# Packing of pair rows into z blocks, and the semaphore that releases a finished block to the scalar engine

A Trainium2 kernel in raw Bass, reviewed for correctness before it was run.

## The reference

~~~python
import numpy as np
import jax
import jax.numpy as jnp
def _softmax(x, axis=-1):
    return jax.nn.softmax(x, axis=axis)
def _gelu(x):
    return jax.nn.gelu(x, approximate=True)
def _silu(x):
    return jax.nn.silu(x)
def _sigmoid(x):
    return jax.nn.sigmoid(x)
def _layernorm(x, axis=-1, eps=1e-05):
    m = jnp.mean(x, axis=axis, keepdims=True)
    v = jnp.var(x, axis=axis, keepdims=True)
    return (x - m) / jnp.sqrt(v + eps)
def _scatter_add(tgt, idx, src, axis=0):
    return tgt.at[idx].add(src)
def _segment_sum(src, seg, n):
    return jax.ops.segment_sum(src, seg, n)
kernel_name = 'mk_dlrm_tower_d1_rec_r8_2623c5'
def setup_inputs(seed: int=0):
    np.random.seed(seed)
    _w = jnp.asarray
    def _rec_inputs():
        import jax
        import jax.numpy as jnp
        _tk = jax.random.key(seed)
        dense_ctx = jax.random.normal(jax.random.fold_in(_tk, 190), (512, 16), jnp.float32)
        ids = jnp.stack([jax.random.randint(jax.random.fold_in(_tk, 200 + f), (512,), 0, v, jnp.int32) for f, v in enumerate([125000, 12500, 1000, 1000, 1000, 125000, 1250, 12500, 1250, 12500, 12500, 125000, 1000, 12500, 1250, 12500, 1250, 1000, 1250, 1250, 1250, 1250, 1250, 1250, 1000, 1250, 12500, 1000, 1000, 1000, 1250, 1250, 1000, 1000, 1000, 1000, 1000, 1000, 1250, 1250])], axis=1)
        tbl_0 = 0.05 * jax.random.normal(jax.random.fold_in(_tk, 500 + 0), (125000, 64), jnp.float32)
        tbl_1 = 0.05 * jax.random.normal(jax.random.fold_in(_tk, 500 + 1), (12500, 64), jnp.float32)
        tbl_2 = 0.05 * jax.random.normal(jax.random.fold_in(_tk, 500 + 2), (1000, 64), jnp.float32)
        tbl_3 = 0.05 * jax.random.normal(jax.random.fold_in(_tk, 500 + 3), (1000, 64), jnp.float32)
        tbl_4 = 0.05 * jax.random.normal(jax.random.fold_in(_tk, 500 + 4), (1000, 64), jnp.float32)
        tbl_5 = 0.05 * jax.random.normal(jax.random.fold_in(_tk, 500 + 5), (125000, 64), jnp.float32)
        tbl_6 = 0.05 * jax.random.normal(jax.random.fold_in(_tk, 500 + 6), (1250, 64), jnp.float32)
        tbl_7 = 0.05 * jax.random.normal(jax.random.fold_in(_tk, 500 + 7), (12500, 64), jnp.float32)
        tbl_8 = 0.05 * jax.random.normal(jax.random.fold_in(_tk, 500 + 8), (1250, 64), jnp.float32)
        tbl_9 = 0.05 * jax.random.normal(jax.random.fold_in(_tk, 500 + 9), (12500, 64), jnp.float32)
        tbl_10 = 0.05 * jax.random.normal(jax.random.fold_in(_tk, 500 + 10), (12500, 64), jnp.float32)
        tbl_11 = 0.05 * jax.random.normal(jax.random.fold_in(_tk, 500 + 11), (125000, 64), jnp.float32)
        tbl_12 = 0.05 * jax.random.normal(jax.random.fold_in(_tk, 500 + 12), (1000, 64), jnp.float32)
        tbl_13 = 0.05 * jax.random.normal(jax.random.fold_in(_tk, 500 + 13), (12500, 64), jnp.float32)
        tbl_14 = 0.05 * jax.random.normal(jax.random.fold_in(_tk, 500 + 14), (1250, 64), jnp.float32)
        tbl_15 = 0.05 * jax.random.normal(jax.random.fold_in(_tk, 500 + 15), (12500, 64), jnp.float32)
        tbl_16 = 0.05 * jax.random.normal(jax.random.fold_in(_tk, 500 + 16), (1250, 64), jnp.float32)
        tbl_17 = 0.05 * jax.random.normal(jax.random.fold_in(_tk, 500 + 17), (1000, 64), jnp.float32)
        tbl_18 = 0.05 * jax.random.normal(jax.random.fold_in(_tk, 500 + 18), (1250, 64), jnp.float32)
        tbl_19 = 0.05 * jax.random.normal(jax.random.fold_in(_tk, 500 + 19), (1250, 64), jnp.float32)
        tbl_20 = 0.05 * jax.random.normal(jax.random.fold_in(_tk, 500 + 20), (1250, 64), jnp.float32)
        tbl_21 = 0.05 * jax.random.normal(jax.random.fold_in(_tk, 500 + 21), (1250, 64), jnp.float32)
        tbl_22 = 0.05 * jax.random.normal(jax.random.fold_in(_tk, 500 + 22), (1250, 64), jnp.float32)
        tbl_23 = 0.05 * jax.random.normal(jax.random.fold_in(_tk, 500 + 23), (1250, 64), jnp.float32)
        tbl_24 = 0.05 * jax.random.normal(jax.random.fold_in(_tk, 500 + 24), (1000, 64), jnp.float32)
        tbl_25 = 0.05 * jax.random.normal(jax.random.fold_in(_tk, 500 + 25), (1250, 64), jnp.float32)
        tbl_26 = 0.05 * jax.random.normal(jax.random.fold_in(_tk, 500 + 26), (12500, 64), jnp.float32)
        tbl_27 = 0.05 * jax.random.normal(jax.random.fold_in(_tk, 500 + 27), (1000, 64), jnp.float32)
        tbl_28 = 0.05 * jax.random.normal(jax.random.fold_in(_tk, 500 + 28), (1000, 64), jnp.float32)
        tbl_29 = 0.05 * jax.random.normal(jax.random.fold_in(_tk, 500 + 29), (1000, 64), jnp.float32)
        tbl_30 = 0.05 * jax.random.normal(jax.random.fold_in(_tk, 500 + 30), (1250, 64), jnp.float32)
        tbl_31 = 0.05 * jax.random.normal(jax.random.fold_in(_tk, 500 + 31), (1250, 64), jnp.float32)
        tbl_32 = 0.05 * jax.random.normal(jax.random.fold_in(_tk, 500 + 32), (1000, 64), jnp.float32)
        tbl_33 = 0.05 * jax.random.normal(jax.random.fold_in(_tk, 500 + 33), (1000, 64), jnp.float32)
        tbl_34 = 0.05 * jax.random.normal(jax.random.fold_in(_tk, 500 + 34), (1000, 64), jnp.float32)
        tbl_35 = 0.05 * jax.random.normal(jax.random.fold_in(_tk, 500 + 35), (1000, 64), jnp.float32)
        tbl_36 = 0.05 * jax.random.normal(jax.random.fold_in(_tk, 500 + 36), (1000, 64), jnp.float32)
        tbl_37 = 0.05 * jax.random.normal(jax.random.fold_in(_tk, 500 + 37), (1000, 64), jnp.float32)
        tbl_38 = 0.05 * jax.random.normal(jax.random.fold_in(_tk, 500 + 38), (1250, 64), jnp.float32)
        tbl_39 = 0.05 * jax.random.normal(jax.random.fold_in(_tk, 500 + 39), (1250, 64), jnp.float32)
        _rk = jax.random.fold_in(_tk, 7)
        W_top1 = 0.0354441 * jax.random.normal(jax.random.fold_in(_tk, 801), (796, 512), jnp.float32)
        W_top2 = 0.0441942 * jax.random.normal(jax.random.fold_in(_tk, 802), (512, 256), jnp.float32)
        W_top3 = 0.0625 * jax.random.normal(jax.random.fold_in(_tk, 803), (256, 1), jnp.float32)
        b_top1 = jnp.zeros((512,), jnp.float32)
        b_top2 = jnp.zeros((256,), jnp.float32)
        return (dense_ctx, ids, tbl_0, tbl_1, tbl_2, tbl_3, tbl_4, tbl_5, tbl_6, tbl_7, tbl_8, tbl_9, tbl_10, tbl_11, tbl_12, tbl_13, tbl_14, tbl_15, tbl_16, tbl_17, tbl_18, tbl_19, tbl_20, tbl_21, tbl_22, tbl_23, tbl_24, tbl_25, tbl_26, tbl_27, tbl_28, tbl_29, tbl_30, tbl_31, tbl_32, tbl_33, tbl_34, tbl_35, tbl_36, tbl_37, tbl_38, tbl_39, W_top1, b_top1, W_top2, b_top2, W_top3)
    dense_ctx, ids, tbl_0, tbl_1, tbl_2, tbl_3, tbl_4, tbl_5, tbl_6, tbl_7, tbl_8, tbl_9, tbl_10, tbl_11, tbl_12, tbl_13, tbl_14, tbl_15, tbl_16, tbl_17, tbl_18, tbl_19, tbl_20, tbl_21, tbl_22, tbl_23, tbl_24, tbl_25, tbl_26, tbl_27, tbl_28, tbl_29, tbl_30, tbl_31, tbl_32, tbl_33, tbl_34, tbl_35, tbl_36, tbl_37, tbl_38, tbl_39, W_top1, b_top1, W_top2, b_top2, W_top3 = _rec_inputs()
    def _L0_rec_setup():
        import jax, jax.numpy as jnp
        import numpy as np
        def _pair_indices(num_fields):
            i_idx, j_idx = np.triu_indices(num_fields, k=1)
            return (jnp.asarray(i_idx), jnp.asarray(j_idx))
        key = jax.random.key(seed)
        k1, k2 = jax.random.split(key)
        B, F, D = (256, 40, 64)
        P = F * (F - 1) // 2
        x = jax.random.normal(k1, (B, F, D), dtype=jnp.float32)
        W = jax.random.normal(k2, (P, D, D), dtype=jnp.float32) * (1.0 / np.sqrt(D))
        return {'x': x, 'W': W}
    _L0_rec_all = _L0_rec_setup()
    _L0_rec_in = {k: v for k, v in _L0_rec_all.items() if k in ('W',)}
    del _L0_rec_all
    return {'dense_ctx': dense_ctx, 'ids': ids, 'tbl_0': tbl_0, 'tbl_1': tbl_1, 'tbl_2': tbl_2, 'tbl_3': tbl_3, 'tbl_4': tbl_4, 'tbl_5': tbl_5, 'tbl_6': tbl_6, 'tbl_7': tbl_7, 'tbl_8': tbl_8, 'tbl_9': tbl_9, 'tbl_10': tbl_10, 'tbl_11': tbl_11, 'tbl_12': tbl_12, 'tbl_13': tbl_13, 'tbl_14': tbl_14, 'tbl_15': tbl_15, 'tbl_16': tbl_16, 'tbl_17': tbl_17, 'tbl_18': tbl_18, 'tbl_19': tbl_19, 'tbl_20': tbl_20, 'tbl_21': tbl_21, 'tbl_22': tbl_22, 'tbl_23': tbl_23, 'tbl_24': tbl_24, 'tbl_25': tbl_25, 'tbl_26': tbl_26, 'tbl_27': tbl_27, 'tbl_28': tbl_28, 'tbl_29': tbl_29, 'tbl_30': tbl_30, 'tbl_31': tbl_31, 'tbl_32': tbl_32, 'tbl_33': tbl_33, 'tbl_34': tbl_34, 'tbl_35': tbl_35, 'tbl_36': tbl_36, 'tbl_37': tbl_37, 'tbl_38': tbl_38, 'tbl_39': tbl_39, 'W_top1': W_top1, 'b_top1': b_top1, 'W_top2': W_top2, 'b_top2': b_top2, 'W_top3': W_top3, 'L0_rec_W': _L0_rec_in['W']}
def reference(dense_ctx, ids, tbl_0, tbl_1, tbl_2, tbl_3, tbl_4, tbl_5, tbl_6, tbl_7, tbl_8, tbl_9, tbl_10, tbl_11, tbl_12, tbl_13, tbl_14, tbl_15, tbl_16, tbl_17, tbl_18, tbl_19, tbl_20, tbl_21, tbl_22, tbl_23, tbl_24, tbl_25, tbl_26, tbl_27, tbl_28, tbl_29, tbl_30, tbl_31, tbl_32, tbl_33, tbl_34, tbl_35, tbl_36, tbl_37, tbl_38, tbl_39, W_top1, b_top1, W_top2, b_top2, W_top3, L0_rec_W):
    import jax
    import jax.numpy as jnp
    def _L0_rec_ref(x, W):
        import jax, jax.numpy as jnp
        import numpy as np
        def _pair_indices(num_fields):
            i_idx, j_idx = np.triu_indices(num_fields, k=1)
            return (jnp.asarray(i_idx), jnp.asarray(j_idx))
        B, F, D = x.shape
        i_idx, j_idx = _pair_indices(F)
        vi = x[:, i_idx, :]
        vj = x[:, j_idx, :]
        viW = jnp.einsum('bpd,pde->bpe', vi, W)
        out = jnp.einsum('bpe,bpe->bp', viW, vj)
        return out
    e = jnp.stack([tbl_0[ids[:, 0]], tbl_1[ids[:, 1]], tbl_2[ids[:, 2]], tbl_3[ids[:, 3]], tbl_4[ids[:, 4]], tbl_5[ids[:, 5]], tbl_6[ids[:, 6]], tbl_7[ids[:, 7]], tbl_8[ids[:, 8]], tbl_9[ids[:, 9]], tbl_10[ids[:, 10]], tbl_11[ids[:, 11]], tbl_12[ids[:, 12]], tbl_13[ids[:, 13]], tbl_14[ids[:, 14]], tbl_15[ids[:, 15]], tbl_16[ids[:, 16]], tbl_17[ids[:, 17]], tbl_18[ids[:, 18]], tbl_19[ids[:, 19]], tbl_20[ids[:, 20]], tbl_21[ids[:, 21]], tbl_22[ids[:, 22]], tbl_23[ids[:, 23]], tbl_24[ids[:, 24]], tbl_25[ids[:, 25]], tbl_26[ids[:, 26]], tbl_27[ids[:, 27]], tbl_28[ids[:, 28]], tbl_29[ids[:, 29]], tbl_30[ids[:, 30]], tbl_31[ids[:, 31]], tbl_32[ids[:, 32]], tbl_33[ids[:, 33]], tbl_34[ids[:, 34]], tbl_35[ids[:, 35]], tbl_36[ids[:, 36]], tbl_37[ids[:, 37]], tbl_38[ids[:, 38]], tbl_39[ids[:, 39]]], axis=1)
    z = _L0_rec_ref(e, L0_rec_W)
    z = z.reshape(z.shape[0], -1)
    h = jnp.concatenate([z, dense_ctx], axis=1)
    h = jnp.maximum(h @ W_top1 + b_top1, 0.0)
    h = jnp.maximum(h @ W_top2 + b_top2, 0.0)
    y = h @ W_top3
    return y
_drawn_inputs = setup_inputs
def setup_inputs(seed=0):
    import zlib
    import numpy as np
    out = dict(_drawn_inputs(seed))
    spreads = {'b_top1': (0.0, 0.1), 'b_top2': (0.0, 0.1)}
    factors = {}
    for name, (base, spread) in spreads.items():
        noise = np.random.default_rng([zlib.crc32(name.encode()), seed]).standard_normal(out[name].shape)
        drawn = base * np.exp(spread * noise) if base else spread * noise
        out[name] = jnp.asarray(drawn.astype(out[name].dtype))
    for name, factor in factors.items():
        out[name] = (out[name] * factor).astype(out[name].dtype)
    return out
~~~

## The kernel before

This version passed the check below.

~~~python
from contextlib import ExitStack
import concourse.bass as bass
from concourse import mybir
F32 = mybir.dt.float32
F32R = mybir.dt.float32r
I32 = mybir.dt.int32
ALU = mybir.AluOpType
ACT = mybir.ActivationFunctionType
ROWS = 128
BANK = 512
FIELDS = 40
DIM = 64
BATCH = 512
DENSE = 16
BATCH_TILES = BATCH // ROWS
FIELD_PAIRS = FIELDS // 2
PAIRS = FIELDS * (FIELDS - 1) // 2
GROUP_SIZES = [4] * 6 + [8] * 2
ROUND = 4
QUAD = 32
GATHER_SLOTS = 4
RAW_SLOTS = 6
SPLIT_SLOTS = 4
Y_SLOTS = 3
P_SLOTS = 4
def pair_index(i, j):
    return i * FIELDS - i * (i + 1) // 2 + (j - i - 1)
class Plan:
    def __init__(self):
        self.tiles = []
        self.group_start = []
        a = 0
        for size in GROUP_SIZES:
            self.group_start.append(len(self.tiles) // ROUND)
            for i in range(a + size - 1):
                first = max(a, i + 1) // 2 * 2
                self.tiles += [(i, j) for j in range(first, a + size, 2)]
            a += size
        assert a == FIELDS and len(self.tiles) % ROUND == 0
        self.rounds = len(self.tiles) // ROUND
        self.halves = 2 * self.rounds
        self.group_start.append(self.rounds)
        self.rows = []
        block, fill, quad = 0, [0, 0, 0, QUAD], 0
        self.blocks = [[None] * ROWS]
        for q in range(DENSE):
            self.blocks[0][3 * QUAD + q] = PAIRS + q
        for i, j in self.tiles:
            n = 1 if i == j else 2
            free = [(quad + s) % 4 for s in range(4) if fill[(quad + s) % 4] + n <= QUAD]
            if not free:
                block, fill = block + 1, [0] * 4
                self.blocks.append([None] * ROWS)
                free = [quad]
            quad = free[0]
            row = fill[quad]
            self.rows.append((block, quad, row))
            for s in range(n):
                at = j + 1 if n == 1 else j + s
                self.blocks[block][quad * QUAD + row + s] = pair_index(i, at)
            fill[quad] += n
            quad = (quad + 1) % 4
        assert all(fill), "every quadrant of the last block must be written"
        self.block_last_half = [
            max(t for t in range(len(self.tiles)) if self.rows[t][0] == b) // 2 for b in range(len(self.blocks))
        ]
        self.split_round = []
        k = 0
        for g, size in enumerate(GROUP_SIZES):
            before = self.group_start[g] - (self.group_start[g - 1] if g else 0)
            m = size // 2
            for s in range(m):
                lead = 1 + (m - 1 - s) * min(3, before // m)
                self.split_round.append(max(0, self.group_start[g] - lead))
                k += 1
    def weight_runs(self, r):
        runs = []
        for s, (i, j) in enumerate(self.tiles[ROUND * r:ROUND * r + ROUND]):
            for e in range(2):
                p = max(0, pair_index(i, j + 1) - 1 + e)
                slot = 2 * s + e
                if runs and runs[-1][0] + runs[-1][1] == p:
                    runs[-1][1] += 1
                else:
                    runs.append([p, 1, slot])
        return runs
    def ops_of_half(self, h):
        (i0, j0), (i1, j1) = self.tiles[2 * h:2 * h + 2]
        return [(0, 2)] if j1 == j0 + 2 else [(0, 1), (1, 1)]
    def splits_on_pool(self, r):
        return r % 4 == 3 if r < 50 else r % 8 != 7
def dlrm_tower(nc, dense_ctx, ids, tables, W_top1, b_top1, W_top2, b_top2, W_top3, W, identity, selectors,
               w1_rows, out):
    plan = Plan()
    H1 = W_top1.shape[1]
    H2 = W_top2.shape[1]
    M1, M2 = H1 // ROWS, H2 // ROWS
    NBLK = len(plan.blocks)
    with ExitStack() as ctx:
        def sb(name, shape, dt=F32):
            return ctx.enter_context(nc.sbuf_tensor(name, shape, dt))
        def psum(name, shape):
            return ctx.enter_context(nc.psum_tensor(name, shape, F32))
        def sem(name):
            return ctx.enter_context(nc.semaphore(name))
        ids_sb = sb("ids_sb", [ROWS, BATCH_TILES, FIELDS], I32)
        w1_rows_sb = sb("w1_rows_sb", [ROWS, NBLK], I32)
        ident = sb("ident", [ROWS, ROWS])
        select = sb("select", [ROWS, 2, 2 * QUAD])
        dense = sb("dense", [ROWS, BATCH_TILES, QUAD])
        gathered = sb("gathered", [ROWS, GATHER_SLOTS, BATCH_TILES, 2 * DIM])
        x_full = sb("x_full", [ROWS, FIELD_PAIRS, BATCH])
        x_split = sb("x_split", [ROWS, FIELDS, BATCH], F32R)
        w_raw = sb("w_raw", [ROWS, RAW_SLOTS, 2 * ROUND, DIM])
        w_hi = sb("w_hi", [ROWS, SPLIT_SLOTS, ROUND * ROWS], F32R)
        w_lo = sb("w_lo", [ROWS, SPLIT_SLOTS, ROUND * ROWS], F32R)
        prod = sb("prod", [ROWS, P_SLOTS, 2, BATCH])
        zT = sb("zT", [ROWS, NBLK, BATCH])
        w1 = sb("w1", [ROWS, NBLK, H1])
        w2 = sb("w2", [ROWS, M1, H2])
        w3 = sb("w3", [ROWS, M2])
        b1 = sb("b1", [ROWS, M1])
        b2 = sb("b2", [ROWS, M2])
        h1 = x_full[:, 0:M1, :]
        h2 = x_full[:, M1:M1 + M2, :]
        y_row = x_full[0:1, M1 + M2, :]
        y_ps = psum("y_ps", [ROWS, Y_SLOTS, 2, BANK])
        z_ps = psum("z_ps", [ROWS, BANK])
        t_ps = psum("t_ps", [ROWS, BANK])
        h1_ps = [t_ps[:, :], y_ps[:, 0, 0, :], y_ps[:, 0, 1, :], y_ps[:, 1, 0, :]]
        h2_ps = [y_ps[:, 1, 1, :], y_ps[:, 2, 0, :]]
        out_ps = y_ps[0:1, 2, 1, :]
        assert M1 == len(h1_ps) and M2 == len(h2_ps)
        ids_loaded = sem("ids_loaded")
        tables_loaded = sem("tables_loaded")
        head_loaded = sem("head_loaded")
        dense_zeroed = sem("dense_zeroed")
        dense_loaded = sem("dense_loaded")
        w1_rows_loaded = sem("w1_rows_loaded")
        w1_loaded = sem("w1_loaded")
        fields_gathered = [sem(f"fields_gathered{s}") for s in range(GATHER_SLOTS)]
        fields_transposed = sem("fields_transposed")
        x_copied = sem("x_copied")
        x_ready = sem("x_ready")
        raw_loaded = [sem(f"raw_loaded{s}") for s in range(RAW_SLOTS)]
        hi_ready = sem("hi_ready")
        lo_ready_dve = sem("lo_ready_dve")
        lo_ready_pool = sem("lo_ready_pool")
        y_ready = sem("y_ready")
        prod_ready = sem("prod_ready")
        prod_used = sem("prod_used")
        z_summed = sem("z_summed")
        z_saved = sem("z_saved")
        h1_summed = sem("h1_summed")
        h1_ready = sem("h1_ready")
        h2_summed = sem("h2_summed")
        h2_ready = sem("h2_ready")
        out_summed = sem("out_summed")
        out_ready = sem("out_ready")
        out_stored = sem("out_stored")
        raw_count, issued = [], [0] * RAW_SLOTS
        runs = [plan.weight_runs(r) for r in range(plan.rounds)]
        for r in range(plan.rounds):
            issued[r % RAW_SLOTS] += 16 * 2 * len(runs[r])
            raw_count.append(issued[r % RAW_SLOTS])
        pool_rounds = [plan.splits_on_pool(r) for r in range(plan.rounds)]
        def wait_lo(engine, r):
            if pool_rounds[r]:
                engine.wait_ge(lo_ready_pool, sum(pool_rounds[:r + 1]))
            else:
                engine.wait_ge(lo_ready_dve, r + 1 - sum(pool_rounds[:r + 1]))
        def wait_lo_all(engine, r):
            on_pool = sum(pool_rounds[:r + 1])
            if on_pool:
                engine.wait_ge(lo_ready_pool, on_pool)
            if r + 1 - on_pool:
                engine.wait_ge(lo_ready_dve, r + 1 - on_pool)
        WEIGHT_LEAD = SPLIT_SLOTS - 1
        def weights_to_split(r):
            if r == 0:
                return range(min(WEIGHT_LEAD + 1, plan.rounds))
            return [r + WEIGHT_LEAD] if r + WEIGHT_LEAD < plan.rounds else []
        def fields_to_split(r):
            return [k for k in range(FIELD_PAIRS) if plan.split_round[k] == r]
        def split_lo(engine, c):
            slot = c % SPLIT_SLOTS
            return engine.tensor_tensor(
                w_lo[:, slot, :], w_raw[:, c % RAW_SLOTS, :, :].rearrange("p n e -> p (n e)"),
                w_hi[:, slot, :].bitcast(F32), ALU.subtract)
        block = ctx.enter_context(nc.Block())
        @block.sync
        def _(sp):
            sp.dma_start(ids_sb[:, :, :], ids.rearrange("(c p) f -> p c f", p=ROWS)).then_inc(ids_loaded, 16)
            for r in range(plan.rounds):
                slot = r % RAW_SLOTS
                if r >= RAW_SLOTS:
                    wait_lo_all(sp, r - RAW_SLOTS)
                for p, n, at in runs[r]:
                    for half in range(2):
                        sp.dma_start(w_raw[half * DIM:half * DIM + DIM, slot, at:at + n, :],
                                     W[p:p + n, :, :].rearrange("p d e -> d p e")).then_inc(raw_loaded[slot], 16)
            sp.wait_ge(out_ready, 1)
            sp.dma_start(out.rearrange("b o -> o b"), y_row).then_inc(out_stored, 16)
            sp.wait_ge(out_stored, 16)
        @block.gpsimd
        def _(pool):
            def gather_fields(k):
                slot = k % GATHER_SLOTS
                if k >= GATHER_SLOTS:
                    pool.wait_ge(fields_transposed, k - GATHER_SLOTS + 1)
                for f in range(2):
                    for c in range(BATCH_TILES):
                        field = 2 * k + f
                        nc.gpsimd.indirect_dma_start(
                            gathered[:, slot, c, f * DIM:f * DIM + DIM], None, tables[field][:, :],
                            bass.IndirectOffsetOnAxis(ap=ids_sb[:, c, field:field + 1], axis=0),
                        ).then_inc(fields_gathered[slot], 16)
            nc.gpsimd.memset(dense[:, :, :], 0.0).then_inc(dense_zeroed, 1)
            pool.wait_ge(ids_loaded, 16)
            for k in range(GATHER_SLOTS):
                gather_fields(k)
            for r in range(plan.rounds):
                for k in fields_to_split(r):
                    if k + GATHER_SLOTS < FIELD_PAIRS:
                        gather_fields(k + GATHER_SLOTS)
                for c in weights_to_split(r):
                    if pool_rounds[c]:
                        pool.wait_ge(hi_ready, c + 1)
                        split_lo(nc.gpsimd, c).then_inc(lo_ready_pool, 1)
                if r == plan.group_start[-2] + 4:
                    pool.wait_ge(w1_rows_loaded, 16)
                    for b in range(NBLK):
                        nc.gpsimd.indirect_dma_start(
                            w1[:, b, :], None, W_top1[:, :],
                            bass.IndirectOffsetOnAxis(ap=w1_rows_sb[:, b:b + 1], axis=0),
                        ).then_inc(w1_loaded, 16)
        @block.scalar
        def _(act):
            act.dma_start(ident[:, :], identity).then_inc(tables_loaded, 16)
            act.dma_start(select[:, :, :], selectors).then_inc(tables_loaded, 16)
            act.wait_ge(dense_zeroed, 1)
            act.dma_start(dense[:, :, 0:DENSE], dense_ctx.rearrange("(c p) q -> p c q", p=ROWS)).then_inc(
                dense_loaded, 16)
            act.dma_start(w1_rows_sb[:, :], w1_rows).then_inc(w1_rows_loaded, 16)
            act.dma_start(w2[:, :, :], W_top2.rearrange("(k p) n -> p k n", p=ROWS)).then_inc(head_loaded, 16)
            act.dma_start(w3[:, :], W_top3.rearrange("(k p) o -> p (k o)", p=ROWS),
                          allow_slow_non_contiguous=True).then_inc(head_loaded, 16)
            act.dma_start(b1[:, :], b_top1.rearrange("(k p) -> p k", p=ROWS),
                          allow_slow_non_contiguous=True).then_inc(head_loaded, 16)
            act.dma_start(b2[:, :], b_top2.rearrange("(k p) -> p k", p=ROWS),
                          allow_slow_non_contiguous=True).then_inc(head_loaded, 16)
            def save_z(b):
                act.wait_ge(z_summed, b + 1)
                nc.scalar.copy(zT[:, b, :], z_ps[:, :]).then_inc(z_saved, 1)
            saved = 0
            for r in range(plan.rounds):
                for k in fields_to_split(r):
                    act.wait_ge(fields_transposed, k + 1)
                    nc.scalar.copy(x_split[0:DIM, 2 * k, :], t_ps[0:DIM, :])
                    nc.scalar.copy(x_split[DIM:, 2 * k + 1, :], t_ps[DIM:, :])
                    nc.scalar.copy(x_full[:, k, :], t_ps[:, :]).then_inc(x_copied, 1)
                for c in weights_to_split(r):
                    act.wait_ge(raw_loaded[c % RAW_SLOTS], raw_count[c])
                    if c >= SPLIT_SLOTS:
                        act.wait_ge(y_ready, 2 * (c - SPLIT_SLOTS) + 2)
                    nc.scalar.copy(w_hi[:, c % SPLIT_SLOTS, :],
                                   w_raw[:, c % RAW_SLOTS, :, :].rearrange("p n e -> p (n e)")).then_inc(hi_ready, 1)
                while saved < NBLK and plan.block_last_half[saved] < 2 * r:
                    save_z(saved)
                    saved += 1
            while saved < NBLK:
                save_z(saved)
                saved += 1
            act.wait_ge(head_loaded, 64)
            for m in range(M1):
                act.wait_ge(h1_summed, m + 1)
                nc.scalar.activation(h1[:, m, :], h1_ps[m], ACT.Relu, bias=b1[:, m:m + 1]).then_inc(h1_ready, 1)
            for m in range(M2):
                act.wait_ge(h2_summed, m + 1)
                nc.scalar.activation(h2[:, m, :], h2_ps[m], ACT.Relu, bias=b2[:, m:m + 1]).then_inc(h2_ready, 1)
            act.wait_ge(out_summed, 1)
            nc.scalar.copy(y_row, out_ps).then_inc(out_ready, 1)
        @block.vector
        def _(dve):
            def products(h):
                dve.wait_ge(y_ready, h + 1)
                if h >= P_SLOTS:
                    dve.wait_ge(prod_used, h - P_SLOTS + 1)
                for t, n in plan.ops_of_half(h):
                    j = plan.tiles[2 * h + t][1]
                    last = nc.vector.tensor_tensor(
                        prod[:, h % P_SLOTS, t:t + n, :], y_ps[:, h % Y_SLOTS, t:t + n, :],
                        x_full[:, j // 2:j // 2 + n, :], ALU.mult)
                last.then_inc(prod_ready, 1)
            for r in range(plan.rounds):
                for k in fields_to_split(r):
                    dve.wait_ge(x_copied, k + 1)
                    nc.vector.tensor_tensor(x_split[DIM:, 2 * k, :], x_full[0:DIM, k, :],
                                            x_split[0:DIM, 2 * k, :].bitcast(F32), ALU.subtract)
                    nc.vector.tensor_tensor(x_split[0:DIM, 2 * k + 1, :], x_full[DIM:, k, :],
                                            x_split[DIM:, 2 * k + 1, :].bitcast(F32),
                                            ALU.subtract).then_inc(x_ready, 1)
                for c in weights_to_split(r):
                    if not pool_rounds[c]:
                        dve.wait_ge(hi_ready, c + 1)
                        split_lo(nc.vector, c).then_inc(lo_ready_dve, 1)
                products(2 * r)
                products(2 * r + 1)
        @block.tensor
        def _(pe):
            have = {"fields": 0}
            def transpose_fields(k):
                slot = k % GATHER_SLOTS
                pe.wait_ge(fields_gathered[slot], 16 * 2 * BATCH_TILES * (k // GATHER_SLOTS + 1))
                if k:
                    pe.wait_ge(x_copied, k)
                for c in range(BATCH_TILES):
                    last = nc.tensor.transpose(t_ps[:, c * ROWS:(c + 1) * ROWS], gathered[:, slot, c, :], ident[:, :])
                last.then_inc(fields_transposed, 1)
            def interact(h):
                r = h // 2
                if h % 2 == 0:
                    pe.wait_ge(hi_ready, r + 1)
                    wait_lo(pe, r)
                if h >= Y_SLOTS:
                    pe.wait_ge(prod_ready, h - Y_SLOTS + 1)
                for t in range(2):
                    i, j = plan.tiles[2 * h + t]
                    need = max(i, j + 1) // 2 + 1
                    if need > have["fields"]:
                        pe.wait_ge(x_ready, need)
                        have["fields"] = need
                    col = (2 * (h % 2) + t) * ROWS
                    for part, weights in enumerate((w_hi, w_lo)):
                        last = nc.tensor.matmul(y_ps[:, h % Y_SLOTS, t, :], weights[:, r % SPLIT_SLOTS, col:col + ROWS],
                                                x_split[:, i, :], start=(part == 0), stop=(part == 1))
                last.then_inc(y_ready, 1)
            opened = set()
            last_of = {(b, q): max(t for t, at in enumerate(plan.rows) if at[:2] == (b, q))
                       for b, q in {at[:2] for at in plan.rows}}
            def sum_rows(h):
                pe.wait_ge(prod_ready, h + 1)
                for t in range(2):
                    tile = 2 * h + t
                    i, j = plan.tiles[tile]
                    b, q, row = plan.rows[tile]
                    if b and not any((b, s) in opened for s in range(4)):
                        pe.wait_ge(z_saved, b)
                    last = nc.tensor.matmul(
                        z_ps[q * QUAD:(q + 1) * QUAD, :],
                        select[:, int(i == j), QUAD - 1 - row:2 * QUAD - 1 - row],
                        prod[:, h % P_SLOTS, t, :], start=(b, q) not in opened, stop=last_of[b, q] == tile)
                    opened.add((b, q))
                    if tile == max(last_of[b, s] for s in range(4) if (b, s) in last_of):
                        last.then_inc(z_summed, 1)
                last_tile_inc(last, h)
            def last_tile_inc(last, h):
                if plan.block_last_half.count(h):
                    pe.nop().then_inc(prod_used, 1)
                else:
                    last.then_inc(prod_used, 1)
            pe.wait_ge(tables_loaded, 32)
            pe.wait_ge(dense_loaded, 16)
            for c in range(BATCH_TILES):
                nc.tensor.matmul(z_ps[3 * QUAD:, c * ROWS:(c + 1) * ROWS], dense[:, c, :], ident[:, :],
                                 start=True, stop=True)
            opened.add((0, 3))
            for r in range(plan.rounds):
                for k in fields_to_split(r):
                    transpose_fields(k)
                interact(2 * r)
                interact(2 * r + 1)
                if r:
                    sum_rows(2 * r - 2)
                    sum_rows(2 * r - 1)
            def layer1(m, blocks):
                for b in blocks:
                    last = nc.tensor.matmul(h1_ps[m], w1[:, b, m * ROWS:(m + 1) * ROWS], zT[:, b, :],
                                            start=(b == 0), stop=(b == NBLK - 1))
                return last
            pe.wait_ge(w1_loaded, 16 * NBLK)
            pe.wait_ge(z_saved, NBLK - 1)
            layer1(0, range(NBLK - 1))
            sum_rows(plan.halves - 2)
            sum_rows(plan.halves - 1)
            for m in range(1, M1):
                layer1(m, range(NBLK - 1))
            pe.wait_ge(z_saved, NBLK)
            for m in range(M1):
                layer1(m, [NBLK - 1]).then_inc(h1_summed, 1)
            pe.wait_ge(head_loaded, 64)
            for m in range(M2):
                for k in range(M1):
                    if m == 0:
                        pe.wait_ge(h1_ready, k + 1)
                    last = nc.tensor.matmul(h2_ps[m], w2[:, k, m * ROWS:(m + 1) * ROWS], h1[:, k, :],
                                            start=(k == 0), stop=(k == M1 - 1))
                last.then_inc(h2_summed, 1)
            for k in range(M2):
                pe.wait_ge(h2_ready, k + 1)
                last = nc.tensor.matmul(out_ps, w3[:, k:k + 1], h2[:, k, :], start=(k == 0), stop=(k == M2 - 1))
            last.then_inc(out_summed, 1)
def kernel(**inputs):
    import numpy as np
    import concourse.bacc as bacc
    from concourse.bass_utils import run_bass_kernel_spmd
    plan = Plan()
    identity = np.eye(ROWS, dtype=np.float32)
    selectors = np.zeros((ROWS, 2, 2 * QUAD), np.float32)
    selectors[:DIM, 0, QUAD - 1] = 1.0
    selectors[DIM:, 0, QUAD] = 1.0
    selectors[DIM:, 1, QUAD - 1] = 1.0
    w1_rows = np.array([[b[p] or 0 for b in plan.blocks] for p in range(ROWS)], np.int32)
    nc = bacc.Bacc("TRN2", target_bir_lowering=False, num_devices=1)
    arrays = {}
    def given(name, array):
        array = np.ascontiguousarray(array)
        arrays[name] = array
        return nc.dram_tensor(name, array.shape, mybir.dt.from_np(array.dtype), kind="ExternalInput").ap()
    of = {name: given(f"in_{name}", a) for name, a in inputs.items()}
    tables = [of[f"tbl_{f}"] for f in range(FIELDS)]
    out = nc.dram_tensor("out_0", (BATCH, 1), F32, kind="ExternalOutput").ap()
    dlrm_tower(nc, of["dense_ctx"], of["ids"], tables, of["W_top1"], of["b_top1"], of["W_top2"], of["b_top2"],
               of["W_top3"], of["L0_rec_W"], given("identity", identity), given("selectors", selectors),
               given("w1_rows", w1_rows), out)
    r = run_bass_kernel_spmd(nc, [arrays], core_ids=[0])
    return r.results[0]["out_0"]
~~~

## The change

The row planner now opens a new z block only at the start of a half (two tiles), so no half spans two blocks. The last matmul of a block is then also the last matmul of its half, and the `prod_used` increment it carries can announce both that the products were consumed and that the block is complete. This removes the `z_summed` semaphore, along with the `nop` that carried `prod_used` when a matmul already carried `z_summed`. `save_z(b)` waits on `prod_used` reaching `plan.block_last_half[b] + 1`.

~~~diff
--- before.py
+++ after.py
@@ -44,12 +44,12 @@
         block, fill, quad = 0, [0, 0, 0, QUAD], 0
         self.blocks = [[None] * ROWS]
         for q in range(DENSE):
             self.blocks[0][3 * QUAD + q] = PAIRS + q
-        for i, j in self.tiles:
+        for t, (i, j) in enumerate(self.tiles):
             n = 1 if i == j else 2
             free = [(quad + s) % 4 for s in range(4) if fill[(quad + s) % 4] + n <= QUAD]
-            if not free:
+            if t % 2 == 0 and sum((QUAD - f) // 2 for f in fill) < 2:
                 block, fill = block + 1, [0] * 4
                 self.blocks.append([None] * ROWS)
                 free = [quad]
             quad = free[0]
@@ -148,9 +148,8 @@
         lo_ready_pool = sem("lo_ready_pool")
         y_ready = sem("y_ready")
         prod_ready = sem("prod_ready")
         prod_used = sem("prod_used")
-        z_summed = sem("z_summed")
         z_saved = sem("z_saved")
         h1_summed = sem("h1_summed")
         h1_ready = sem("h1_ready")
         h2_summed = sem("h2_summed")
@@ -249,9 +248,9 @@
                           allow_slow_non_contiguous=True).then_inc(head_loaded, 16)
             act.dma_start(b2[:, :], b_top2.rearrange("(k p) -> p k", p=ROWS),
                           allow_slow_non_contiguous=True).then_inc(head_loaded, 16)
             def save_z(b):
-                act.wait_ge(z_summed, b + 1)
+                act.wait_ge(prod_used, plan.block_last_half[b] + 1)
                 nc.scalar.copy(zT[:, b, :], z_ps[:, :]).then_inc(z_saved, 1)
             saved = 0
             for r in range(plan.rounds):
                 for k in fields_to_split(r):
@@ -350,16 +349,9 @@
                         z_ps[q * QUAD:(q + 1) * QUAD, :],
                         select[:, int(i == j), QUAD - 1 - row:2 * QUAD - 1 - row],
                         prod[:, h % P_SLOTS, t, :], start=(b, q) not in opened, stop=last_of[b, q] == tile)
                     opened.add((b, q))
-                    if tile == max(last_of[b, s] for s in range(4) if (b, s) in last_of):
-                        last.then_inc(z_summed, 1)
-                last_tile_inc(last, h)
-            def last_tile_inc(last, h):
-                if plan.block_last_half.count(h):
-                    pe.nop().then_inc(prod_used, 1)
-                else:
-                    last.then_inc(prod_used, 1)
+                last.then_inc(prod_used, 1)
             pe.wait_ge(tables_loaded, 32)
             pe.wait_ge(dense_loaded, 16)
             for c in range(BATCH_TILES):
                 nc.tensor.matmul(z_ps[3 * QUAD:, c * ROWS:(c + 1) * ROWS], dense[:, c, :], ident[:, :],
~~~

## The check

The check is the build for the chip, then a run in the instruction-level simulator with its race detector on. The run must end, and the outputs must be finite and agree with the reference within bounds. The ways it can end:

A. it passes
B. a data race: two accesses to the same memory (SBUF, PSUM or DRAM) that nothing orders, a PSUM bank conflict among them
C. a semaphore race: a wait that different increments can meet, or an increment or clear that is not ordered with a wait and can change what the wait sees
D. deadlock or hang: instructions wait on each other for ever, whether the build finds the cycle, the simulator stops, or the run times out
E. NaN or inf turns up in an output or on the way
F. wrong values: finite, but they differ from the reference by more than the check allows
G. a read of memory that was never written or still holds another tile's data, or an access out of bounds
H. the build refuses the kernel: no space, an operand or instruction that the hardware rules do not allow, or a check of the builder such as low-precision accumulation
I. the chip stops the program with an error

## The review, before the run

**Packing.** The guard is now `if t % 2 == 0 and sum((QUAD - f) // 2 for f in fill) < 2`. The danger is an odd tile with an empty `free`, where `free[0]` would raise.
- If the guard does not fire at an even tile, at least two two-row places exist, so `free` is non-empty.
- That tile removes at most one such place, whether `n` is 1 or 2. At least one place remains for the odd tile, which needs at most two rows.
- If the guard fires, `fill` is all zero and 64 places exist.

Block 0 starts at `[0, 0, 0, QUAD]`, which gives 48 places and leaves the dense rows alone.

**Block count and waste.** When the guard fires, at most one quadrant has 2 or 3 free rows and the others have at most 1, so at most 6 rows are lost per block. There are 780 pair rows. Block 0 holds 96 and each later block 128.
- Six blocks hold 736, so a seventh is needed.
- Seven blocks hold 864, against 780 + 6·6 = 816 at worst.

NBLK therefore stays 7, and `w1`, `zT` and the `16 * NBLK` wait keep their sizes. The last block gets 44 to 80 rows dealt round-robin, so `assert all(fill)` holds and `save_z` reads no unwritten quadrant.

**Unused rows.** Each block's first matmul in a quadrant has `start=True` and writes all 32 rows, with zeros outside the selected ones. An abandoned row is therefore 0 in `zT`, and W_top1 row 0, fetched through `b[p] or 0`, is multiplied by zero. A two-row tile still requires `fill + 2 <= QUAD`, so the select window never drops its second row.

**`prod_used` counts.** There are 400 tiles, hence 100 rounds and 200 halves. `sum_rows` runs for halves 0 to 197 in the loop and for 198 and 199 in the tail. Each call gives one increment on its last matmul, and only PE increments. After half h the value is h + 1, so `act.wait_ge(prod_used, plan.block_last_half[b] + 1)` is met exactly when block b's last half completes. For the last block that value is 200, which is reached.

**z_ps write against ACT read.** All of block b's matmuls precede that increment on PE. The Trainium skill's PSUM page says matmuls complete in program order and that an increment attached to the matmul is a completion signal. Because blocks change only at even tiles, no block b+1 matmul sits in the half that releases block b. The next half opens block b+1 behind `pe.wait_ge(z_saved, b)` with the new block number, so PE cannot overwrite the bank during the copy. The old mid-half block change would have broken this wait; the new guard excludes it.

**prod slot reuse.** DVE waits for `prod_used` at `h - P_SLOTS + 1`. The increment now always rides the last reading matmul. This is stronger than the old `pe.nop()`, which the same page says does not signal completion.

**Deadlock.** ACT saves in the first round r with `block_last_half < 2 * r`, so the last half is 2r-2 or 2r-1.
- If it is 2r-2, PE finishes `sum_rows(2r-2)` and waits for `z_saved` before `sum_rows(2r-1)`. ACT needs only `prod_used` at 2r-1, which has arrived.
- Before that wait, ACT in round r needs `y_ready` up to 2r and that round's transposes. PE does both before its sums.
- DVE's `products(2r+1)` needs `prod_used` at 2r-2 only.

In the tail, `pe.wait_ge(z_saved, NBLK - 1)` precedes `sum_rows(plan.halves - 2)`. The last block has at least 44 rows, at least 11 halves, so block 5 ends well before half 198 and is saved inside the loop.

**Leftovers.** No use of `z_summed` or `last_tile_inc` remains. `last_of` still feeds `stop`. Head buffers that reuse `t_ps`, `y_ps` and `x_full` are ordered as before. Matmul dtypes and the per-row arithmetic are unchanged.

The least trusted place is the coupling between the even-tile guard and the `save_z` wait. The capacity argument above closes it.

Chances: A 0.95, B 0.01, C 0.01, D 0.01, E 0.002, F 0.008, G 0.003, H 0.005, I 0.002.

Forecast: A

## The result

The version passed the check.

## An earlier try

An earlier version of this change deadlocked:

~~~text
DeadlockException: Deadlock detected!
simulate(): machine quiescent with 11 timeline(s) still parked — deadlock:
  core 0 I-1268: parked on SemWait { wait: SyncWait { sync_type: semaphore, id: 125, ant_name: Some("prod_used"), wait_mode: sem_ge_imm, wait_value: Some(26), wait_reg: None }, receive_overhead_ns: 8 }
  core 0 I-1270: parked on DeviceAcquire { device: Engine { engine: Activation, component: WAIT_STAGE }, role: OTHER, parts: DeviceParts { mask: 65535, mode: 0 } }
  core 0 I-1728: parked on SemWait { wait: SyncWait { sync_type: semaphore, id: 120, ant_name: Some("hi_ready"), wait_mode: sem_ge_imm, wait_value: Some(18), wait_reg: None }, receive_overhead_ns: 7 }
  core 0 I-1730: parked on DeviceAcquire { device: Engine { engine: DVE, component: WAIT_STAGE }, role: OTHER, parts: DeviceParts { mask: 65535, mode: 0 } }
  core 0 I-188: parked on SemWait { wait: SyncWait { sync_type: semaphore, id: 121, ant_name: Some("lo_ready_dve"), wait_mode: sem_ge_imm, wait_value: Some(14), wait_reg: None }, receive_overhead_ns: 0 }
  core 0 I-2657: parked on DeviceAcquire { device: Engine { engine: PE, component: WAIT_STAGE }, role: OTHER, parts: DeviceParts { mask: 65535, mode: 0 } }
[cut]
~~~

From that version to this one:

~~~diff
--- before.py
+++ after.py
@@ -45,10 +45,10 @@
         self.blocks = [[None] * ROWS]
         for q in range(DENSE):
             self.blocks[0][3 * QUAD + q] = PAIRS + q
-        for i, j in self.tiles:
+        for t, (i, j) in enumerate(self.tiles):
             n = 1 if i == j else 2
             free = [(quad + s) % 4 for s in range(4) if fill[(quad + s) % 4] + n <= QUAD]
-            if not free:
+            if t % 2 == 0 and sum((QUAD - f) // 2 for f in fill) < 2:
                 block, fill = block + 1, [0] * 4
                 self.blocks.append([None] * ROWS)
                 free = [quad]
~~~

## Which parts matter

Each of these was run through the same check:

- the change without its part at lines 152 to 152 (from `z_summed = sem("z_summed")`) of the kernel before: passed the check

## Why

**What decides it.** Block b is released on `prod_used`, and PE starts block b+1 only after `z_saved`. This works only if no half holds tiles of both blocks. The earlier try has the new wait without the new packing and deadlocked. With the packing added, the version passed.

**The earlier try, counted out.** Block 0 has 96 places in quadrants 0 to 2, and tiles go round these three. Single-row tiles 0, 3, 12 and 15 land in quadrant 0, and 32 and 35 in quadrant 2. Quadrant 1 is full after tile 46. Tile 49 fills quadrant 2 and tile 50 fills quadrant 0. Tile 51 finds nothing free and opens block 1. Tiles 50 and 51 are both in half 25, so `block_last_half[0]` is 25 and ACT waits for 26. The tool printed that value for `prod_used`.

- On PE, in `sum_rows(25)`, the order is: matmul of tile 50, `pe.wait_ge(z_saved, b)` with b = 1, matmul of tile 51, then the increment of `prod_used` to 26.
- On ACT, in `save_z(0)`, the order is: the wait for `prod_used` at 26, the copy, then the increment of `z_saved`.

ACT therefore waits for an increment that lies behind PE's wait, and PE's wait is for an increment that lies behind ACT's. PE's `z_saved` wait is not among the printed lines, so that side rests on the code. The `hi_ready` wait for 18 fits DVE at weight round 17, in its round 14. ACT stands in its round 13, the first with 25 < 2r, having copied weight rounds 0 to 16. That wait is a consequence.

**Why the kernel before did not need this.** There the matmul of the block's last tile incremented `z_summed` itself, ahead of PE's wait. A block change inside a half was harmless.

**The new packing.** `if t % 2 == 0 and sum((QUAD - f) // 2 for f in fill) < 2:` runs at tile 50, where only quadrant 0 has room for two rows. The sum is 1, so block 1 opens there. Block 0 ends with tile 49 in half 24, and ACT waits for 25, which PE reaches before it asks for `z_saved`. Two rows of block 0 are given up. They hold zero, because the first matmul of each quadrant writes all 32 rows.

**Slips that would break it (not run).**
- `t % 2 == 0 and not free` would let tile 50 into quadrant 0, and tile 51 would fail at `free[0]`. The threshold of two places prevents this.
- Dropping the `+ 1` in `act.wait_ge(prod_used, plan.block_last_half[b] + 1)` would release the copy after half 23. Half 24 could then still be writing `z_ps`.

**Other orders.** `last.then_inc(prod_used, 1)` rides the last matmul that reads the `prod` slot, so DVE's wait at `h - P_SLOTS + 1` covers the reuse. The count is h + 1 after half h, and 200 at the end. NBLK stays 7 by the capacity count.

**The part left out.** Keeping the declaration `z_summed = sem("z_summed")` also passed, so removing it is cleanup.

**Not settled.** No run tried the new packing with the old semaphore, or any other threshold.

## On a chip

The release relies on one increment on a half's last matmul covering earlier matmuls into other quadrants. The Trainium skill's page on PSUM supports this, saying matmuls complete in program order and that an increment on a trailing `nop` is no completion signal. Timing and accuracy on a chip are not shown.

## The review in hindsight

The forecast was right. The deciding step was: "Because blocks change only at even tiles, no block b+1 matmul sits in the half that releases block b." The review then named what the guard protects against: "The old mid-half block change would have broken this wait; the new guard excludes it." The earlier try shows that wait broken, as a deadlock, a form which the review did not name.

It also closed the danger the guard brings in, an odd tile with an empty `free`, by counting two-row places. The bound of at most 6 lost rows per block kept NBLK at 7, so no buffer size and no wait count taken from `NBLK` moved.

The review gave no numbers for where the old packing would have split a half. Counting block 0's quadrants gives tiles 50 and 51 of half 25, and shows that the guard acts already at the first block boundary. This would have made the argument concrete, but its absence left no gap.

## What to carry to other kernels

When two semaphores are merged into one, compare where each increment sat relative to the producer's own waits. An increment that moves behind a wait can close a cycle, as it did here when a half straddled two blocks. If the data layout is changed to keep a release point at the end of a work unit, count the capacity at each boundary, and check that the later items of the unit still find room.
